# A change to a kernel

A Trainium2 kernel in raw Bass. Each change is traced through the code before it is run; then its result is given, and at the end why.

## The inputs

From the reference program:

~~~python
kernel_name = 'mk_recurrent_d2_jaxref_r8_5f2796'
~~~

The reference program's inputs, by name, type and shape:

~~~text
L0_attn_x: float32 [8, 512, 128]
L0_attn_down_w: float32 [128, 64]
L0_attn_down_b: float32 [64]
L0_attn_up_w: float32 [64, 128]
L0_attn_up_b: float32 [128]
L0_attn_norm1_w: float32 [64]
L0_attn_norm2_w: float32 [128]
L0_attn_qkv1_w: float32 [32, 96]
L0_attn_qkv1_b: float32 [96]
L0_attn_proj1_w: float32 [32, 32]
L0_attn_proj1_b: float32 [32]
L0_attn_rpb1: float32 [19, 8]
L0_attn_qkv2_w: float32 [32, 96]
L0_attn_qkv2_b: float32 [96]
L0_attn_proj2_w: float32 [32, 32]
L0_attn_proj2_b: float32 [32]
L0_attn_rpb2: float32 [39, 8]
L0_attn_ffn_w1: float32 [128, 256]
L0_attn_ffn_b1: float32 [256]
L0_attn_ffn_w2: float32 [256, 128]
L0_attn_ffn_b2: float32 [128]
L0_ffn_gate_w: float32 [8, 128]
L0_ffn_gate_b: float32 [8]
L0_ffn_w1: float32 [8, 256, 128]
L0_ffn_b1: float32 [8, 256]
L0_ffn_w3: float32 [8, 256, 128]
L0_ffn_b3: float32 [8, 256]
L0_ffn_w2: float32 [8, 128, 128]
L0_ffn_b2: float32 [8, 128]
L0_ffn_sw1: float32 [256, 128]
L0_ffn_sb1: float32 [256]
L0_ffn_sw3: float32 [256, 128]
L0_ffn_sb3: float32 [256]
L0_ffn_sw2: float32 [128, 128]
L0_ffn_sb2: float32 [128]
L1_attn_wq: float32 [128, 128]
L1_attn_wk: float32 [128, 128]
L1_attn_wv: float32 [128, 128]
L1_attn_wo: float32 [128, 128]
L1_attn_pope_bias: float32 [16, 8]
L1_ffn_ln_weight: float32 [128]
L1_ffn_router_w: float32 [128, 8]
L1_ffn_w1: float32 [8, 128, 352]
L1_ffn_w3: float32 [8, 128, 352]
L1_ffn_w2: float32 [8, 352, 128]
~~~

## The kernel

This version passes the check below. Parts that the changes do not touch are left out, as marked.

~~~python
from contextlib import ExitStack
import numpy as np
import concourse.bass as bass
from concourse import mybir
F32 = mybir.dt.float32
F32R = mybir.dt.float32r
ALU = mybir.AluOpType
ACT = mybir.ActivationFunctionType
AX = mybir.AxisListType
B, T, D = 8, 512, 128
FIRST = -1
NT = T // 128
E = 8
WIN = (10, 20)
SHIFT = (5, 10)
NWIN = (13, 7)
GRP = (WIN[0] * NWIN[0], WIN[1] * NWIN[1])
PADT = 520
XIT_W = SHIFT[1] + 4 * GRP[1]
CHUNKS = [(1, w, 1) for w in range(NWIN[1])] + [(0, 0, 5), (0, 5, 5), (0, 10, 3)]
CHUNK_AT = {5: (0, 2), 6: (2, 4), 7: (4, 6), 8: (6, 8), 9: (8, 10)}
WEXP_AT = (12, 13)
FRONT = 19
AHEAD = 2
OUT_AT = {4: 0, 8: 1, 12: 2, 16: 3}
TURN_AT = {6: 0, 10: 1, 14: 2, 17: 3}
S_AT = (0, NWIN[0] * WIN[0] ** 2)
S_W = S_AT[1] + NWIN[1] * WIN[1] ** 2
H1, HD1 = 16, 8
FF = 352
FCH = [(0, 128), (128, 128), (256, 96)]
NCH = len(FCH)
V_W = H1 * (HD1 + 1) + 32 - (HD1 + 1)
SMALL = 51
SETUP_H, SETUP_V, SETUP_P, SETUP_A = 4, 13, 41, 2
SETUP_W = SETUP_V + 2
CHUNKS_BY = 28
LEAD = 10
SROWS = 48
LIMIT, ALPHA = 7.0, 1.702
COUNTED = {
    "TensorE":
        "tp tp0 logits gpair lpair y cwt proj up ffn1 ffn2 qk v fh1 fh3 mpair y1 oq mt st pv wo "
        "f_tp down f_logits qkv S",
    "ScalarE":
        "evac evac0 lexp h3g h3l th ys ys1 cwT ppT sqs sqs0 gelu qabs qexp qln v_sb fth ex silu silu0 "
        "f_evac f_lexp qkv_sb wexp0 wexp1",
    "GpSimd":
        "rstd rstd0 lc xb emb_sin acc acc1 pstep f_rstd f_xb wsub1 wpv1",
    "VectorE":
        "stats xn lsub cw cw0 gused lused gg a x1 h h0 layer0 xrh mag "
        "emb_cos hi lo mx m2 fused oe ot out step "
        "f_stats f_xn f_lsub xi_sq xi prod S_sb wmax0 wmax1 wsub0 wsum0 wsum1 wpv0 wout0 wout1",
    "DMA":
        "stacked max_stacked",
    "all":
        "arrived",
}
def plan1():
    pairs, out, c = 2 * H1, [], 0
    for n in range(pairs + 1):
        upto = min(E * NCH, LEAD + (E * NCH - LEAD) * n // CHUNKS_BY)
        while c < upto:
            out.append(("chunk", c))
            if c % NCH == 1 and c > NCH:
                out.append(("down", c // NCH - 1))
            c += 1
            if c == E * NCH:
                out.append(("down", E - 1))
        if n < pairs:
            out.append(("max", n))
    return out
def ff_bank(c, s):
    return (4, 5, 7)[(2 * c + s) % 3]
def build(nc, A):
    ctx = ExitStack()
    with ctx:
        def sb(name, shape, dt=F32):
            return ctx.enter_context(nc.sbuf_tensor(name, shape, dt))
        sem = {n: ctx.enter_context(nc.semaphore(n)) for n in " ".join(COUNTED.values()).split()}
        numbers = sorted(s.num for s in sem.values())
        counted = range(numbers[0], numbers[-1] + 1)
        assert len(counted) == len(numbers)
        released = ctx.enter_context(nc.semaphore("released"))
        seen = ctx.enter_context(nc.semaphore("seen"))
        x_loaded = ctx.enter_context(nc.semaphore("x_loaded"))
        small_loaded = ctx.enter_context(nc.semaphore("small_loaded"))
        w0_loaded = ctx.enter_context(nc.semaphore("w0_loaded"))
        moe_loaded = ctx.enter_context(nc.semaphore("moe_loaded"))
        stage_loaded = ctx.enter_context(nc.semaphore("stage_loaded"))
        zeroed = ctx.enter_context(nc.semaphore("zeroed"))
        setup = ctx.enter_context(nc.semaphore("setup"))
        setup_pool = ctx.enter_context(nc.semaphore("setup_pool"))
        setup_act = ctx.enter_context(nc.semaphore("setup_act"))
        stacked, max_stacked, arrived = sem["stacked"], sem["max_stacked"], sem["arrived"]
        stored = ctx.enter_context(nc.semaphore("stored"))
        IDENT = sb("IDENT", [128, 128])
        HEADSUM = sb("HEADSUM", [128, 128])
        REV = sb("REV", [128, E])
        NHALF = sb("NHALF", [128, NT])
        DOWN = sb("DOWN", [128, 64])
        DOWNB = sb("DOWNB", [128, 64])
        N1W = sb("N1W", [64, 1])
        N2W = sb("N2W", [128, 1])
        WQKV = sb("WQKV", [64, 2, 96])
        QKVB = sb("QKVB", [128, 2, 3])
        PROJ = sb("PROJ", [128, 2, 4, 32])
        PROJB = sb("PROJB", [64, 1])
        UPW = sb("UPW", [64, 128])
        UPB = sb("UPB", [128, 128])
        RPB = [sb(f"RPB{r}", [128, 2 * WIN[r] - 1]) for r in range(2)]
        BIAS = [sb(f"BIAS{r}", [128, WIN[r], WIN[r]]) for r in range(2)]
        MASK = [sb(f"MASK{r}", [128, WIN[r], WIN[r]]) for r in range(2)]
# ... lines 114 to 117 left out
        GATEW = sb("GATEW", [128, E])
        GATEB = sb("GATEB", [128, E])
# ... lines 120 to 124 left out
        WATT = sb("WATT", [128, 4, 128])
        POPEB = sb("POPEB", [128, 1])
        TRIG = sb("TRIG", [128, 4, T])
        PB = sb("PB", [128, 6])
        LNW = sb("LNW", [128, 1])
        ROUTW = sb("ROUTW", [128, E])
        W1H = sb("W1H", [128, E, 2, FF], F32R)
        W1L = sb("W1L", [128, E, 2, FF], F32R)
        W1D = sb("W1D", [128, E, NCH, 128])
        XIN = sb("XIN", [128, NT, 128])
        STAT = sb("STAT", [128, NT, 6])
        MV = sb("MV", [128, NT, 2])
        VAR = sb("VAR", [128, NT])
        RSTD = sb("RSTD", [128, NT])
        SQ = sb("SQ", [128, NT])
        XA = sb("XA", [128, NT, 128])
        XNT = sb("XNT", [128, T])
        XI = sb("XI", [128, NT, 64])
        XIT = sb("XIT", [64, XIT_W])
        QKV = [sb(f"QKV{r}", [128, 3, GRP[r]]) for r in range(2)]
        SC = sb("SC", [128, 4096])
        WM = [sb(f"WM{r}", [128, GRP[r]]) for r in range(2)]
        WO = [sb(f"WO{r}", [128, GRP[r]]) for r in range(2)]
        X1 = sb("X1", [128, NT, 128])
        H = sb("H", [128, NT, 128])
        HT = sb("HT", [128, T])
        G = sb("G", [128, 2, 512])
        S0 = sb("S0", [128, NT, 128])
        RT = sb("RT", [128, 8, NT, E])
        RS = sb("RS", [128, 6, NT])
        CW = sb("CW", [128, NT, E])
        WORK = sb("WORK", [128, 1024 + S_W])
        ACC = sb("ACC", [128, NT, 128])
        XRH = sb("XRH", [128, T], F32R)
        XRL = sb("XRL", [128, T], F32R)
        QS = sb("QS", [128, 8, T], F32R)
        KS = sb("KS", [128, 8, T], F32R)
        V = sb("V", [128, NT, V_W])
        MX = sb("MX", [128, NT, H1])
        DEN = sb("DEN", [128, 4, 16])
        PS = ctx.enter_context(nc.psum_tensor("PS", [128, 8, 512], F32))
        A4 = WORK[:, 0:2048].rearrange("p (c n) -> p c n", c=4)
        A8 = WORK[:, 0:4096].rearrange("p (c n) -> p c n", c=8)
        AA, H3 = A4[:, 0:2, :], A4[:, 2:4, :]
        UL = WORK[:, 2048:4096].rearrange("p (c b n) -> p c b n", c=2, b=2)
        TH = WORK[:, 4096:5120].rearrange("p (c n) -> p c n", c=2)
        WS = WORK[:, 1024:1024 + S_W]
        PPT = HT[0:64, :]
        CWT = XA[0:E].rearrange("p t f -> p (t f)")
        XN = X1
        YS = S0
        EH = SC[:, 0:4 * T].rearrange("p (c n) -> p c n", c=4)
        M2 = G[0:H1]
        EF = UL.rearrange("p a b n -> p (a b) n")
        P = SC[:, 0:4096].rearrange("p (s a n) -> p s a n", s=2, a=4)
        STAGE = SC[:, 0:4 * 2 * FF].rearrange("p (e b f) -> p e b f", e=4, b=2)
        ntok = lambda ap: ap.rearrange("p (t f) -> p t f", t=NT)
        def bc(ap, shape, axis):
            return ap.unsqueeze(axis).to_broadcast(shape)
        def end_pass(eng, i, last=False):
            all_done(eng, i, last)
            eng.sem_inc(arrived, 1)
            eng.wait_ge(released, i + 2)
        def all_done(eng, i, last):
            if i is not FIRST:
                eng.wait_ge(sem["out"], 1)
            if not last:
                eng.wait_ge(sem["layer0"], 1)
        block = ctx.enter_context(nc.Block())
        @block.sync
        def _(sp):
# ... lines 196 to 200 left out
            def small(dst, src):
                sp.dma_start(dst, src).then_inc(small_loaded, 16)
                n[0] += 1
# ... lines 204 to 238 left out
            for c, (f, m) in enumerate(FCH):
                sp.dma_start(W1D[0:m, :, c, :], A["w2"][:, f:f + m, :].rearrange("e f d -> f e d")).then_inc(moe_loaded, 16)
            for half in range(2):
                if half:
# ... lines 243 to 245 left out
                sp.dma_start(STAGE[:, :, 1, :], A["w3"][es].rearrange("e d f -> d e f")).then_inc(stage_loaded, 16)
            def one_pass(i, last):
                if not last:
                    sp.dma_start(XIN[:], x_t[i + 1]).then_inc(x_loaded, 16)
                for part, src in (("hi", EH), ("lo", EF)):
                    sp.wait_ge(sem[part], 1)
                    for dst, first, blocks in ((QS, 0, (0, 0, 1)), (KS, 2, (0, 1, 0))):
                        for r, low in enumerate(blocks):
# ... lines 254 to 260 left out
                for par in range(2):
                    for part in range(2):
                        row = 64 * par + SROWS + part
                        sp.dma_start(QS[row:row + 1, :, :].bitcast(F32),
                                     M2[8 * par:8 * par + 8, part, :]).then_inc(max_stacked, 16)
                sp.wait_ge(sem["out"], 1)
                sp.dma_start(y_t[i], S0[:]).then_inc(stored, 16)
# ... lines 268 to 276 left out
        def _(pe):
            def signal(ins, name):
                ins.then_inc(sem[name], 1)
            def transposes(i, src, rows, bank, name="tp"):
                for t in range(NT):
                    ins = pe.transpose(PS[0:rows, bank, 128 * t:128 * t + 128], src[:, t, :], IDENT[:])
                signal(ins, name)
            def tok_matmul(bank, width, lhs, rhs, name):
                out = PS[:, bank, 0:NT * width].rearrange("p (t f) -> p t f", t=NT)
                for t in range(NT):
                    ins = pe.matmul(out[:, t, :], lhs[:, 128 * t:128 * t + 128], rhs, start=True, stop=True)
                signal(ins, name)
            def expert_pairs(k):
                for pair, ready, used in ((0, "gpair", "gused"), (1, "lpair", "lused")):
                    if k:
                        pe.wait_ge(sem[used], k)
                    for m in range(2):
                        ins = pe.matmul(PS[:, 2 * pair + m, :], W0[:, k, 2 * pair + m, :], XNT[:],
                                        start=True, stop=True)
                    signal(ins, ready)
            def layer0(i):
                for k in range(E + 3):
                    if k <= E and (k or i is FIRST):
                        expert_pairs(k)
                    if k >= 2:
# ... lines 302 to 308 left out
                        for t in range(NT):
                            out = PS[:, 6 + e % 2, 128 * t:128 * t + 128]
                            if shared:
                                pe.matmul(out, CWT[:, 128 * t:128 * t + 128], B0D[:], start=True, stop=False)
                            ins = pe.matmul(out, AA[:, e % 2, 128 * t:128 * t + 128], W0D[:, e, :],
                                            start=not shared, stop=True)
                        signal(ins, "y")
                    tail0(i, k)
# ... lines 317 to 322 left out
            def front(i, n):
                if n == 0:
                    pe.wait_ge(sem["f_xn"], 1)
                    transposes(i, XN, 128, 4, "f_tp")
                if n == 1:
                    pe.wait_ge(sem["f_evac"], 1)
                    for t in range(NT):
                        ins = pe.matmul(PS[:, 5, 256 + E * t:256 + E * t + E], XNT[:, 128 * t:128 * t + 128], GATEW[:],
                                        start=True, stop=True)
                    signal(ins, "f_logits")
                    tok_matmul(5, 64, XNT, DOWN[:], "down")
                if n == 3:
                    pe.wait_ge(sem["xi"], 1)
                    transposes(i, XI, 64, 4, "f_tp")
                if n == 4:
                    pe.wait_ge(sem["f_evac"], 2)
                    pe.wait_ge(sem["f_lsub"], 1)
                    for r in range(2):
                        for g in range(4):
                            for c in range(3):
                                a = SHIFT[r] + g * GRP[r]
                                ins = pe.matmul(PS[32 * g:32 * g + 32, 5 - r, c * GRP[r]:(c + 1) * GRP[r]],
                                                WQKV[:, r, 32 * c:32 * c + 32], XIT[:, a:a + GRP[r]],
                                                start=True, stop=True)
                        signal(ins, "qkv")
                if n - 1 in CHUNK_AT:
                    for c in range(*CHUNK_AT[n - 1]):
                        r, w, m = CHUNKS[c]
                        width = m * WIN[r] ** 2
                        pe.wait_ge(sem["prod"], c + 1)
                        if c >= 2:
                            pe.wait_ge(sem["S_sb"], c - 1)
                        else:
                            pe.wait_ge(sem["qkv_sb"], 2)
                        signal(pe.matmul(PS[:, 4 + c % 2, 0:width], HEADSUM[:], G[:, c % 2, 0:width],
                                         start=True, stop=True), "S")
            def tail0(i, k):
                if k == 1:
                    pe.wait_ge(sem["wout0"], 1)
                    pe.wait_ge(sem["wout1"], 1)
                    for r in range(2):
                        for g in range(4):
                            a = SHIFT[r] + g * GRP[r]
                            n = min(GRP[r], T - a)
                            out = PS[32 * r:32 * r + 32, 4, :]
                            ins = pe.matmul(out[:, a:a + n], PROJ[:, r, g, :], WO[r][:, 0:n], start=True, stop=True)
                        ins = pe.matmul(out[:, 0:SHIFT[r]], PROJ[:, r, 3, :],
                                        WO[r][:, PADT - a:PADT - a + SHIFT[r]], start=True, stop=True)
                    signal(ins, "proj")
                if k == 2:
                    pe.wait_ge(sem["ppT"], 1)
                    if i is not FIRST:
                        pe.wait_ge(sem["out"], 1)
                    tok_matmul(5, 128, PPT, UPW[:], "up")
                    pe.wait_ge(sem["cw0"], 1)
                    for t in range(NT):
                        ins = pe.transpose(PS[0:E, 7, 128 * t:128 * t + 128], CW[:, t, :], IDENT[:])
                    signal(ins, "cwt")
                if k == 5:
                    pe.wait_ge(sem["h0"], 1)
                    transposes(i, H, 128, 4, "tp0")
                if k == 6:
                    pe.wait_ge(sem["evac0"], 1)
                    for c in range(2):
                        signal(pe.matmul(PS[:, 5 - c, :], FW1[:, 128 * c:128 * c + 128], HT[:],
                                         start=True, stop=True), "ffn1")
            def scores_for_max(i, h, half):
                n = 2 * h + half
                if n >= 2:
                    pe.wait_ge(sem["mx"], n - 1)
                rows = slice(64 * (h % 2), 64 * (h % 2) + SROWS)
                for s in range(2):
                    t = 2 * half + s
                    ins = pe.matmul(PS[:, 2 * half + s, :], QS[rows, h // 2, 128 * t:128 * t + 128],
                                    KS[rows, h // 2, :], start=True, stop=True)
                signal(ins, "mpair")
            def ff_pair(i, c):
                e, (f, m) = c // NCH, FCH[c % NCH]
                for s in range(2):
                    if s == 0 and c >= 2:
                        pe.wait_ge(sem["fused"], c - 1)
                    if s == 1 and c:
                        pe.wait_ge(sem["fth"], c)
                    for n, (w, x) in enumerate(((W1H, XRH), (W1H, XRL), (W1L, XRH))):
                        ins = pe.matmul(PS[0:m, ff_bank(c, s), :], w[:, e, s, f:f + m], x[:], start=n == 0, stop=n == 2)
                    signal(ins, ("fh1", "fh3")[s])
            def ff_down(i, e):
                pe.wait_ge(sem["fused"], NCH * (e + 1))
                if e:
                    pe.wait_ge(sem["ys1"], e)
                for c, (f, m) in enumerate(FCH):
                    for t in range(NT):
                        ins = pe.matmul(PS[:, 6, 128 * t:128 * t + 128],
                                        A8[0:m, (NCH * e + c) % 8, 128 * t:128 * t + 128], W1D[0:m, e, c, :],
                                        start=c == 0 and t == 0, stop=c == NCH - 1 and t == NT - 1,
                                        skip_group_check=True)
                signal(ins, "y1")
            def layer1(i, last):
                pe.wait_ge(sem["xn"], 1)
                transposes(i, X1, 128, 0)
                pe.wait_ge(sem["evac"], 1)
                for n in range(2):
                    signal(pe.matmul(PS[:, 2 + n, :], WATT[:, n, :], XNT[:], start=True, stop=True), "qk")
                tok_matmul(0, 128, XNT, WATT[:, 2, :], "v")
                pe.wait_ge(sem["h"], 1)
                transposes(i, H, 128, 1)
                pe.wait_ge(sem["evac"], 2)
                tok_matmul(6, E, HT, ROUTW[:], "logits")
                pe.wait_ge(sem["xrh"], 2)
                for what, n in plan1():
                    if what == "chunk":
                        ff_pair(i, n)
                    elif what == "down":
                        if n == 0:
                            pe.wait_ge(sem["lsub"], 1)
                        ff_down(i, n)
                    else:
                        if n == 0:
# ... lines 441 to 443 left out
                pe.wait_ge(sem["mx"], 32)
                pe.wait_ge(sem["fused"], E * NCH)
                for t in range(NT):
                    ins = pe.transpose(PS[0:H1, 7, 128 * t:128 * t + 128], MX[:, t, :], IDENT[:])
                signal(ins, "mt")
                if not last:
                    for n in range(AHEAD):
                        front(i, n)
                pe.wait_ge(max_stacked, 16 * 4)
                for n in range(4 * NT + 2):
                    if n < 4 * NT:
                        k = n % NT
                        for half in range(2):
                            if n:
                                pe.wait_ge(sem["ex"], 2 * n - 1 + half)
                            for a in range(2 * half, 2 * half + 2):
                                h = n // NT * 4 + a
                                rows = slice(64 * (h % 2), 64 * (h % 2) + SROWS + 2)
                                ins = pe.matmul(PS[:, a, :], KS[rows, h // 2, 128 * k:128 * k + 128],
                                                QS[rows, h // 2, :], start=True, stop=True)
                            signal(ins, "st")
                    if 1 <= n <= 4 * NT:
# ... lines 466 to 469 left out
                        if n == 5:
                            pe.wait_ge(sem["ys1"], E)
                        if g >= 2 and k == 0:
                            pe.wait_ge(sem["ot"], g - 1)
                        for a in range(4):
# ... lines 475 to 478 left out
                    if n in TURN_AT:
# ... lines 480 to 484 left out
                        signal(ins, "oq")
                    if not last:
                        front(i, n + AHEAD)
                if not last:
                    expert_pairs(0)
                pe.wait_ge(sem["ot"], 4)
# ... lines 491 to 500 left out
            end_pass(pe, FIRST)
            pe.wait_ge(moe_loaded, 16 * NCH)
            pe.wait_ge(setup, SETUP_W)
            with pe.Fori(0, B - 1) as i:
                layer1(i, False)
                layer0(i)
                end_pass(pe, i)
            layer1(B - 1, True)
            end_pass(pe, B - 1, True)
        @block.scalar
        def _(act):
            def go(name, *a, **k):
                act.activation(*a, **k).then_inc(sem[name], 1)
# ... lines 514 to 518 left out
            def layer0(i):
                act.wait_ge(sem["wout0"], 1)
                act.wait_ge(sem["wout1"], 1)
                for k in range(E + 3):
                    if k <= E:
                        for s, (ready, used, done) in enumerate((("gpair", "gused", "h3g"), ("lpair", "lused", "h3l"))):
                            act.wait_ge(sem[ready], k + 1)
                            if k:
                                act.wait_ge(sem[used], k)
                            go(done, H3[:, s, :], PS[:, 2 * s + 1, :], ACT.Identity, bias=B0[:, k, 2 * s + 1:2 * s + 2])
                        act.wait_ge(sem["gg"], k + 1)
                        if k >= 2:
                            act.wait_ge(sem["a"], k - 1)
                        go("th", TH[:, k % 2, :], UL[:, k % 2, 0, :], ACT.Silu, scale=ALPHA)
                    if k >= 2:
# ... lines 534 to 537 left out
                        if e:
                            act.wait_ge(sem["acc"], e)
                        weighted(6 + e % 2, "ys", CW[:, :, e:e + 1] if e < E else None)
                    tail0(i, k)
                act.wait_ge(sem["acc"], E + 1)
                go("silu0", TH[:, 0, :], ACC[:].rearrange("p t f -> p (t f)"), ACT.Tanh, scale=0.5)
            def weighted(bank, name, gate):
                for t in range(NT):
                    ins = act.activation(YS[:, t, :], PS[:, bank, 128 * t:128 * t + 128], ACT.Copy,
                                         scale=1.0 / ALPHA if gate is None else gate[:, t, :])
                ins.then_inc(sem[name], 1)
            def front(i, n):
                if n == 0:
                    act.wait_ge(sem["f_tp"], 1)
                    go("f_evac", XNT[:], PS[:, 4, :], ACT.Copy)
                if n == 2:
                    act.wait_ge(sem["f_lsub"], 1)
                    go("f_lexp", RT[:, 1], RT[:, 0], ACT.Exp)
                if n == 3:
                    act.wait_ge(sem["f_tp"], 2)
                    act.activation(XIT[:, 0:T], PS[0:64, 4, :], ACT.Copy, scale=N1W[:, 0:1])
                    go("f_evac", XIT[:, PADT:PADT + SHIFT[1]], PS[0:64, 4, 0:SHIFT[1]], ACT.Copy, scale=N1W[:, 0:1])
                if n == 4:
                    for r in range(2):
                        act.wait_ge(sem["qkv"], r + 1)
                        for c in range(3):
                            ins = act.activation(QKV[r][:, c, :], PS[:, 5 - r, c * GRP[r]:(c + 1) * GRP[r]],
                                                 ACT.Identity, bias=QKVB[:, r, c:c + 1], scale=0.5 if c == 0 else 1.0)
                        ins.then_inc(sem["qkv_sb"], 1)
                if n in WEXP_AT:
                    r = WEXP_AT.index(n)
                    act.wait_ge(sem[f"wsub{r}"], 1)
                    s = WS[:, S_AT[r]:S_AT[r] + GRP[r] * WIN[r]]
                    go(f"wexp{r}", s, s, ACT.Exp)
            def tail0(i, k):
                if k == 1:
                    act.wait_ge(sem["proj"], 1)
                    if i is not FIRST:
                        act.wait_ge(sem["wo"], 1)
                    go("ppT", PPT, PS[0:64, 4, :], ACT.Identity, bias=PROJB[:, 0:1])
                if k == 2:
                    act.wait_ge(sem["cwt"], 1)
                    if i is not FIRST:
                        act.wait_ge(sem["out"], 1)
                    go("cwT", CWT, PS[0:E, 7, :], ACT.Copy, scale=ALPHA ** 2)
# ... lines 583 to 592 left out
            def square_sums(name):
                for t in range(NT):
                    ins = act.activation(H[:, t, :], X1[:, t, :], ACT.Square, accum_out=SQ[:, t:t + 1])
                ins.then_inc(sem[name], 1)
            def layer1(i, last):
                act.wait_ge(sem["xn"], 1)
                square_sums("sqs")
                act.wait_ge(sem["tp"], 1)
                go("evac", XNT[:], PS[:, 0, :], ACT.Copy)
                for n in range(2):
                    act.wait_ge(sem["qk"], n + 1)
                    go("qabs", AA[:, n, :], PS[:, 2 + n, :], ACT.Abs)
                act.wait_ge(sem["tp"], 2)
                go("evac", HT[:], PS[:, 1, :], ACT.Copy, scale=LNW[:, 0:1])
                for n in range(2):
                    act.wait_ge(sem["qabs"], n + 1)
                    go("qexp", AA[:, n, :], AA[:, n, :], ACT.Exp, scale=-1.0)
                act.wait_ge(sem["lsub"], 1)
                go("lexp", RT[:, 1], RT[:, 0], ACT.Exp)
                for n in range(2):
                    act.wait_ge(sem["qexp"], n + 1)
                    go("qln", AA[:, n, :], AA[:, n, :], ACT.Ln, bias=1.0)
                act.wait_ge(sem["v"], 1)
                heads = V[:, :, 0:H1 * (HD1 + 1)].rearrange("p t (h d) -> p t h d", h=H1)
                go("v_sb", heads[:, :, :, 0:HD1], PS[:, 0, :].rearrange("p (t h d) -> p t h d", t=NT, h=H1), ACT.Copy)
                for what, n in plan1():
                    if what == "chunk":
                        m = FCH[n % NCH][1]
                        act.wait_ge(sem["fh1"], n + 1)
                        if n >= 2:
                            act.wait_ge(sem["fused"], n - 1)
                        go("fth", TH[0:m, n % 2, :], PS[0:m, ff_bank(n, 0), :], ACT.Silu)
                    elif what == "down":
                        act.wait_ge(sem["y1"], n + 1)
                        if n == 0:
                            act.wait_ge(sem["cw"], 1)
                        if n:
                            act.wait_ge(sem["acc1"], n)
                        weighted(6, "ys1", CW[:, :, n:n + 1])
                if not last:
                    for n in range(AHEAD):
                        front(i, n)
                for n in range(4 * NT):
                    for half in range(2):
                        act.wait_ge(sem["st"], 2 * n + half + 1)
                        if n >= 2:
                            act.wait_ge(sem["pv"], n - 1)
                        go("ex", P[:, n % 2, 2 * half:2 * half + 2, :], PS[:, 2 * half:2 * half + 2, :], ACT.Exp,
                           scale=HD1 ** -0.5)
                    if not last:
                        front(i, n + AHEAD)
                act.wait_ge(sem["tp"], 3)
                go("evac", HT[:], PS[:, 7, :], ACT.Copy)
                act.wait_ge(sem["acc1"], E)
                go("silu", G[:, 0, :], ACC[:].rearrange("p t f -> p (t f)"), ACT.Tanh, scale=0.5)
            for n in range(FRONT):
                front(FIRST, n)
# ... lines 650 to 655 left out
            with act.Fori(0, B - 1) as i:
                layer1(i, False)
                layer0(i)
                end_pass(act, i)
            layer1(B - 1, True)
            end_pass(act, B - 1, True)
        @block.gpsimd
        def _(pool):
            n = [0]
            def init(ins):
                n[0] += 1
                ins.then_inc(setup_pool, 1)
                pool.wait_ge(setup_pool, n[0])
# ... lines 669 to 689 left out
            pool.wait_ge(setup, SETUP_V)
            done = {}
            def go(name, ins):
                done[name] = done.get(name, 0) + 1
                ins.then_inc(sem[name], 1)
                pool.wait_ge(sem[name], done[name])
            def rsqrt(i, src, scale, eps, name="rstd"):
                go("pstep", pool.tensor_scalar(VAR[:], src, scale, eps, ALU.mult, ALU.add))
                go(name, pool.tensor_tensor(RSTD[:], VAR[:], NHALF[:], ALU.pow))
            def layernorm_front(i):
                pool.wait_ge(sem["f_stats"], 1)
                rsqrt(i, MV[:, :, 1], 1.0, 1e-5, "f_rstd")
            def front(i):
                pool.wait_ge(sem["f_tp"], 1)
                go("f_xb", pool.tensor_tensor(X1[:], XN[:], bc(UPB[:], [128, NT, 128], 1), ALU.add))
                pool.wait_ge(sem["xi_sq"], 1)
                rsqrt(i, SQ[:], 1.0 / 64, 1e-6, "f_rstd")
                w = WIN[1]
                s = WS[:, S_AT[1]:S_AT[1] + GRP[1] * w].rearrange("p (n k) -> p n k", k=w)
                pool.wait_ge(sem["wmax1"], 1)
                go("wsub1", pool.tensor_tensor(s, s, bc(WM[1][:], [128, GRP[1], w], 2), ALU.subtract))
                pool.wait_ge(sem["wexp1"], 1)
                pool.wait_ge(sem["wsum1"], 1)
                s = s.rearrange("p (w q) k -> p w q k", q=w)
                v = QKV[1][:, 2, :].rearrange("p (w k) -> p w k", k=w)
                go("wpv1", pool.tensor_tensor(s, s, bc(v, [128, NWIN[1], w, w], 2), ALU.mult))
            def layer0(i):
                for k in range(E + 3):
                    if k <= E:
                        v = UL[:, k % 2, 1, :]
                        pool.wait_ge(sem["lused"], k + 1)
                        go("lc", pool.tensor_scalar(v, v, LIMIT, -LIMIT, ALU.min, ALU.max))
                    if k >= 2:
                        e = k - 2
# ... lines 724 to 726 left out
                        else:
                            if i is not FIRST:
                                pool.wait_ge(sem["out"], 1)
                            go("acc", pool.tensor_tensor(ACC[:], YS[:], bc(SB0D[:], [128, NT, 128], 1), ALU.add))
                    if k == 3:
                        pool.wait_ge(sem["sqs0"], 1)
                        rsqrt(i, SQ[:], 1.0 / 128, 1e-6, "rstd0")
                    if k == 5:
                        pool.wait_ge(sem["h0"], 1)
                        go("xb", pool.tensor_tensor(X1[:], X1[:], bc(FB2[:], [128, NT, 128], 1), ALU.add))
            def layer1(i, last):
                pool.wait_ge(sem["stats"], 1)
                rsqrt(i, MV[:, :, 1], 1.0, 1e-5)
                pool.wait_ge(sem["sqs"], 1)
                rsqrt(i, SQ[:], 1.0 / 128, 1e-5)
                for n in range(2):
                    pool.wait_ge(sem["mag"], n + 1)
                    go("emb_sin", pool.tensor_tensor(EF[:, 2 * n + 1, :], H3[:, n, :], TRIG[:, 2 * n + 1, :], ALU.mult))
                for e in range(E):
                    pool.wait_ge(sem["ys1"], e + 1)
                    if e:
                        go("acc1", pool.tensor_tensor(ACC[:], YS[:], ACC[:], ALU.add))
                    else:
                        go("acc1", pool.tensor_copy(ACC[:], YS[:]))
                    if e == 4 and not last:
                        layernorm_front(i)
                if not last:
                    front(i)
            def close(i, last=False):
                all_done(pool, i, last)
                pool.wait_ge(arrived, 4)
                pool.sem_clear(counted)
                pool.sem_inc(released, 1)
                done.clear()
            layernorm_front(FIRST)
            front(FIRST)
            layer0(FIRST)
            close(FIRST)
            with pool.Fori(0, B - 1) as i:
                layer1(i, False)
                layer0(i)
                close(i)
            layer1(B - 1, True)
            close(B - 1, True)
        @block.vector
        def _(dve):
            count = [0]
            def go(name, ins):
                ins.then_inc(sem[name], 1)
            def step(i, ins):
                count[0] += 1
                ins.then_inc(sem["step"], 1)
                dve.wait_ge(sem["step"], count[0])
            n = [0]
            def init(ins):
                n[0] += 1
                ins.then_inc(setup, 1)
                dve.wait_ge(setup, n[0])
            dve.wait_ge(small_loaded, 16 * SMALL)
            pi = float(np.pi)
            init(dve.tensor_scalar(PB[:, 0:1], POPEB[:], 0.0, -2.0 * pi, ALU.min, ALU.max))
            init(dve.tensor_scalar(PB[:, 1:2], PB[:, 0:1], pi, 0.5, ALU.add, ALU.mult))
            init(dve.scalar_tensor_tensor(PB[:, 2:3], PB[:, 1:2], -1.0, PB[:, 1:2], ALU.mult, ALU.min))
            init(dve.tensor_scalar(PB[:, 2:3], PB[:, 2:3], pi / 2, None, ALU.add))
            assert n[0] == SETUP_H
# ... lines 792 to 795 left out
            init(dve.tensor_scalar(PB[:, 2:3], PB[:, 0:1], -1.0, None, ALU.mult))
            for m, (first, second) in enumerate(((0, 0), (1, 2))):
                init(dve.tensor_scalar(TRIG[:, 2 + m, :], TRIG[:, m, :], PB[:, 1:2], None, ALU.mult))
                init(dve.scalar_tensor_tensor(TRIG[:, 2 + m, :], TRIG[:, 1 - m, :], PB[:, second:second + 1],
# ... lines 800 to 816 left out
            def routing_logits(i, pre, logits):
                dve.wait_ge(sem[pre + "logits"], 1)
                step(i, dve.tensor_reduce(RS[:, 0], logits, AX.X, ALU.max))
                go(pre + "lsub", dve.tensor_tensor(RT[:, 0], logits, bc(RS[:, 0], [128, NT, E], 2), ALU.subtract))
            def routing(i, name, biased, scale):
                routing_scores(i, biased)
                for pick in range(2):
                    routing_pick(i, biased, pick)
                routing_weights(i, name, scale)
            def routing_scores(i, biased):
                s4 = [128, NT, E]
                step(i, dve.tensor_reduce(RS[:, 1], RT[:, 1], AX.X, ALU.add))
                step(i, dve.reciprocal(RS[:, 2], RS[:, 1]))
                step(i, dve.tensor_tensor(RT[:, 1], RT[:, 1], bc(RS[:, 2], s4, 2), ALU.mult))
                if biased:
                    step(i, dve.tensor_tensor(RT[:, 2], RT[:, 1], bc(GATEB[:], s4, 1), ALU.add))
            def routing_pick(i, biased, pick):
                s4 = [128, NT, E]
                key = 5 if pick else 2 if biased else 1
                hot = RT[:, 3 + pick]
                step(i, dve.tensor_reduce(RS[:, 3], RT[:, key], AX.X, ALU.max))
                step(i, dve.tensor_tensor(hot, RT[:, key], bc(RS[:, 3], s4, 2), ALU.is_equal))
                step(i, dve.tensor_tensor(hot, hot, bc(REV[:], s4, 1), ALU.mult))
                step(i, dve.tensor_reduce(RS[:, 3], hot, AX.X, ALU.max))
                step(i, dve.tensor_tensor(hot, hot, bc(RS[:, 3], s4, 2), ALU.is_equal))
                if pick == 0:
                    step(i, dve.scalar_tensor_tensor(RT[:, 5], hot, -1e30, RT[:, key], ALU.mult, ALU.add))
            def routing_weights(i, name, scale):
                step(i, dve.tensor_tensor(RT[:, 6], RT[:, 3], RT[:, 4], ALU.add))
                go(name, dve.scalar_tensor_tensor(CW[:], RT[:, 6], scale, RT[:, 1], ALU.mult, ALU.mult))
                dve.wait_ge(sem[name], 1)
            def layer0(i):
                for k in range(E + 3):
                    if k <= E:
                        for s, (pair, h3, used) in enumerate((("gpair", "h3g", "gused"), ("lpair", "h3l", "lused"))):
                            dve.wait_ge(sem[pair], k + 1)
                            dve.wait_ge(sem[h3], k + 1)
# ... lines 854 to 858 left out
                        u = UL[:, k % 2, 0, :]
                        go("gg", dve.tensor_scalar(u, u, LIMIT, None, ALU.min))
                    if 1 <= k <= E + 1:
                        e = k - 1
# ... lines 863 to 877 left out
                dve.wait_ge(sem["layer0"], 1)
            def layernorm_front(i):
                dve.wait_ge(x_loaded, 16 * (i + 2))
                layernorm(i, "f_", XIN, XN)
            def window_scores(r):
                return WS[:, S_AT[r]:S_AT[r] + GRP[r] * WIN[r]].rearrange("p (n k) -> p n k", k=WIN[r])
            def window_max(i, r):
                w, lastw = WIN[r], (PADT // WIN[r] - 1) % NWIN[r]
                s = WS[96:128, S_AT[r] + lastw * w * w:S_AT[r] + (lastw + 1) * w * w]
                step(i, dve.tensor_tensor(s, s, MASK[r][96:128].rearrange("p q k -> p (q k)"), ALU.add))
                go(f"wmax{r}", dve.tensor_reduce(WM[r][:], window_scores(r), AX.X, ALU.max))
            def window_sum(i, r):
                dve.wait_ge(sem[f"wexp{r}"], 1)
                go(f"wsum{r}", dve.tensor_reduce(WM[r][:], window_scores(r), AX.X, ALU.add))
                dve.wait_ge(sem[f"wsum{r}"], 1)
                step(i, dve.reciprocal(WM[r][:], WM[r][:]))
            def window_out(i, r):
                dve.wait_ge(sem[f"wpv{r}"], 1)
                step(i, dve.tensor_reduce(WO[r][:], window_scores(r), AX.X, ALU.add))
                go(f"wout{r}", dve.tensor_tensor(WO[r][:], WO[r][:], WM[r][:], ALU.mult))
            def front(i, n):
                if n == 1:
                    dve.wait_ge(sem["down"], 1)
                    square = HT[:, 0:NT * 64].rearrange("p (t f) -> p t f", t=NT)
                    step(i, dve.tensor_tensor(XI[:], ntok(PS[:, 5, 0:256]), bc(DOWNB[:], [128, NT, 64], 1), ALU.add))
                    step(i, dve.tensor_tensor(square, XI[:], XI[:], ALU.mult))
                    go("xi_sq", dve.tensor_reduce(SQ[:], square, AX.X, ALU.add))
                    routing_logits(i, "f_", ntok(PS[:, 5, 256:256 + NT * E]))
                if n == 2:
                    dve.wait_ge(sem["f_rstd"], 2)
                    go("xi", dve.tensor_tensor(XI[:], XI[:], bc(RSTD[:], [128, NT, 64], 2), ALU.mult))
                if n in CHUNK_AT or n - 2 in CHUNK_AT:
                    if n == min(CHUNK_AT):
                        dve.wait_ge(sem["qkv_sb"], 2)
                        if i is not FIRST:
                            dve.wait_ge(max_stacked, 16 * 4)
                    for c in range(*CHUNK_AT.get(n - 2, (0, 0))):
                        r, w, m = CHUNKS[c]
                        a = WIN[r] ** 2
                        dve.wait_ge(sem["S"], c + 1)
                        dst = WS[:, S_AT[r] + w * a:S_AT[r] + (w + m) * a].rearrange("p (w a) -> p w a", w=m)
                        src = PS[:, 4 + c % 2, 0:m * a].rearrange("p (w a) -> p w a", w=m)
                        bias = BIAS[r][:].rearrange("p q k -> p (q k)")
                        go("S_sb", dve.tensor_tensor(dst, src, bc(bias, [128, m, a], 1), ALU.add))
                        dve.wait_ge(sem["S_sb"], c + 1)
                    for c in range(*CHUNK_AT.get(n, (0, 0))):
                        r, w, m = CHUNKS[c]
                        q, kk = (QKV[r][:, j, :].rearrange("p (w q) -> p w q", q=WIN[r])[:, w:w + m] for j in range(2))
                        full = [128, m, WIN[r], WIN[r]]
                        if c >= 2:
                            dve.wait_ge(sem["S"], c - 1)
                        dst = G[:, c % 2, 0:m * WIN[r] ** 2].rearrange("p (w q k) -> p w q k", w=m, q=WIN[r])
                        go("prod", dve.tensor_tensor(dst, bc(q, full, 3), bc(kk, full, 2), ALU.mult))
                if n == 10:
                    window_max(i, 1)
                if n == 11:
                    window_max(i, 0)
                    dve.wait_ge(sem["wmax0"], 1)
                    s = window_scores(0)
                    go("wsub0", dve.tensor_tensor(s, s, bc(WM[0][:], [128, GRP[0], WIN[0]], 2), ALU.subtract))
                if n == 13:
                    window_sum(i, 0)
                    s = window_scores(0).rearrange("p (w q) k -> p w q k", q=WIN[0])
                    v = QKV[0][:, 2, :].rearrange("p (w k) -> p w k", k=WIN[0])
                    go("wpv0", dve.tensor_tensor(s, s, bc(v, [128, NWIN[0], WIN[0], WIN[0]], 2), ALU.mult))
                    window_out(i, 0)
                if n == 14:
                    window_sum(i, 1)
                if n == 18:
                    window_out(i, 1)
            def tail0(i, k):
                if k == 0:
                    dve.wait_ge(sem["f_lexp"], 1)
                    if i is not FIRST:
                        dve.wait_ge(sem["ys1"], E)
                    routing(i, "cw0", True, 1.0 / ALPHA)
                if k == 2:
                    dve.wait_ge(sem["up"], 1)
                    go("x1", dve.tensor_tensor(X1[:], ntok(PS[:, 5, :]), X1[:], ALU.add))
                if k == 4:
                    dve.wait_ge(sem["x1"], 1)
                    dve.wait_ge(sem["rstd0"], 1)
                    go("h0", dve.tensor_tensor(H[:], X1[:], bc(RSTD[:], [128, NT, 128], 2), ALU.mult))
            def chunk(i, c):
                m = FCH[c % NCH][1]
                th = TH[0:m, c % 2, :]
                dve.wait_ge(sem["fh3"], c + 1)
                dve.wait_ge(sem["fth"], c + 1)
                if c == 4:
                    dve.wait_ge(stacked, 16 * 24)
                if c >= 8:
                    dve.wait_ge(sem["y1"], (c - 8) // NCH + 1)
                go("fused", dve.tensor_tensor(A8[0:m, c % 8, :], PS[0:m, ff_bank(c, 1), :], th, ALU.mult))
            def row_max(i, h, half):
                dve.wait_ge(sem["mpair"], 2 * h + half + 1)
                go("mx", dve.tensor_reduce(MX[:, 2 * half:2 * half + 2, 8 * (h % 2) + h // 2], PS[:, 2 * half:2 * half + 2, :], AX.X, ALU.max))
            def layer1(i, last):
                layernorm(i, "", XA, X1)
                dve.wait_ge(sem["xn"], 1)
                dve.wait_ge(sem["rstd"], 2)
                go("h", dve.tensor_tensor(H[:], X1[:], bc(RSTD[:], [128, NT, 128], 2), ALU.mult))
                dve.wait_ge(sem["evac"], 2)
                go("xrh", dve.tensor_copy(XRH[:], HT[:]))
                dve.wait_ge(sem["xrh"], 1)
                go("xrh", dve.tensor_tensor(XRL[:], HT[:], XRH[:].bitcast(F32), ALU.subtract))
                routing_logits(i, "", ntok(PS[:, 6, 0:NT * E]))
                for n in range(2):
                    dve.wait_ge(sem["qln"], n + 1)
                    go("mag", dve.scalar_tensor_tensor(H3[:, n, :], PS[:, 2 + n, :], 0.0, AA[:, n, :], ALU.max, ALU.add))
                for n in range(2):
                    dve.wait_ge(sem["mag"], n + 1)
                    go("emb_cos", dve.tensor_tensor(EF[:, 2 * n, :], H3[:, n, :], TRIG[:, 2 * n, :], ALU.mult))
                for what, n in plan1():
                    if what == "chunk":
                        chunk(i, n)
                        if n == 0:
                            dve.wait_ge(sem["emb_cos"], 2)
                            dve.wait_ge(sem["emb_sin"], 2)
                            go("hi", dve.tensor_copy(EH.bitcast(F32R), EF))
                        if n == 1:
                            dve.wait_ge(sem["hi"], 1)
                            go("lo", dve.tensor_tensor(EF, EF, EH, ALU.subtract))
                        if n == 2:
                            dve.wait_ge(sem["lexp"], 1)
                            routing_scores(i, False)
                            routing_pick(i, False, 0)
                        if n == 3:
                            routing_pick(i, False, 1)
                            routing_weights(i, "cw", 1.0)
                    elif what == "max":
                        row_max(i, n // 2, n % 2)
                        if n == 24 and not last:
                            layernorm_front(i)
                dve.wait_ge(sem["mt"], 1)
                go("m2", dve.tensor_scalar(M2[:, 0, :].bitcast(F32R), PS[0:H1, 7, :], -1.0, None, ALU.mult))
                dve.wait_ge(sem["m2"], 1)
                go("m2", dve.scalar_tensor_tensor(M2[:, 1, :].bitcast(F32R), PS[0:H1, 7, :], -1.0, M2[:, 0, :],
                                                  ALU.mult, ALU.subtract))
                if not last:
                    for n in range(AHEAD):
                        front(i, n)
                for n in range(4 * NT + 2):
                    if not last:
                        front(i, n + AHEAD)
                    if n in OUT_AT:
                        g = OUT_AT[n]
                        dve.wait_ge(sem["pv"], NT * (g + 1))
                        if g == 0:
                            dve.wait_ge(sem["y1"], E)
                        if g >= 2:
                            dve.wait_ge(sem["oq"], g - 1)
                        go("oe", dve.tensor_copy(A4[:, g % 2, :], PS[:, 7 - g % 2, :]))
                    if n in TURN_AT:
                        g = TURN_AT[n]
                        dve.wait_ge(sem["oq"], g + 1)
                        o = PS[:, 7 - g % 2, :].rearrange("p (t a r) -> p t a r", t=NT, a=4)
                        den = DEN[:, g, :].rearrange("p (t a) -> p t a", t=NT)
                        step(i, dve.reciprocal(den, o[:, :, :, HD1]))
                        dst = H[:].rearrange("p t (h d) -> p t h d", h=H1)[:, :, 4 * g:4 * g + 4]
                        go("ot", dve.tensor_tensor(dst, o[:, :, :, 0:HD1], bc(den, [128, NT, 4, HD1], 3), ALU.mult))
                dve.wait_ge(sem["silu"], 1)
                step(i, dve.scalar_tensor_tensor(ACC[:], ntok(G[:, 0, :]), 1.0, ACC[:], ALU.add, ALU.mult))
                dve.wait_ge(sem["wo"], 1)
                step(i, dve.scalar_tensor_tensor(ACC[:], ACC[:], 0.5, ntok(PS[:, 5, :]), ALU.mult, ALU.mult))
                go("out", dve.tensor_tensor(S0[:], ACC[:], XA[:], ALU.add))
            layernorm_front(FIRST)
            for n_front in range(FRONT):
                front(FIRST, n_front)
# ... lines 1046 to 1057 left out
            count[0] = 0
            layer1(B - 1, True)
            end_pass(dve, B - 1, True)
def kernel(**inputs):
    import concourse.bacc as bacc
# ... lines 1063 to 1079 left out
    arrays = {
# ... lines 1081 to 1083 left out
        "rev": np.tile(np.arange(E, 0, -1, dtype=np.float32), (128, 1)),
# ... lines 1085 to 1098 left out
    ins, aps = {}, {}
    for n, a in arrays.items():
        ins[f"in_{n}"] = dense(a)
        aps[n] = nc.dram_tensor(f"in_{n}", a.shape, mybir.dt.from_np(a.dtype), kind="ExternalInput").ap()
    aps["y"] = nc.dram_tensor("out_y", (B * T, D), F32, kind="ExternalOutput").ap()
    build(nc, aps)
    r = run_bass_kernel_spmd(nc, [ins], core_ids=[0])
    return r.results[0]["out_y"].reshape(B, T, D)
~~~

## The check

Each version is built for the chip and then run in the instruction-level simulator with its race detector on. The run must end, and the outputs must be finite and agree with the reference within bounds. A version can fail by a data race, a semaphore race, a deadlock, NaN or inf, wrong values, a read of memory that it has not written, or a refusal by the build. The simulator fills memory that was never written with NaN and refuses most reads of bytes that still belong to an earlier tile.

## Change 1, to the kernel above

~~~diff
--- before.py
+++ after.py
@@ -34,8 +34,10 @@
 SMALL = 51
 SETUP_H, SETUP_V, SETUP_P, SETUP_A = 4, 13, 41, 2
 SETUP_W = SETUP_V + 2
-CHUNKS_BY = 28
-LEAD = 10
+ITEMS = {"c": "chunk", "d": "down", "m": "max"}
+FRONT_AFTER = 5
+LEAD = "cccdcdcdcd"
+PATTERN = "cmdcmmd"
 SROWS = 48
 LIMIT, ALPHA = 7.0, 1.702
 COUNTED = {
@@ -57,19 +59,24 @@
         "arrived",
 }
 def plan1():
-    pairs, out, c = 2 * H1, [], 0
-    for n in range(pairs + 1):
-        upto = min(E * NCH, LEAD + (E * NCH - LEAD) * n // CHUNKS_BY)
-        while c < upto:
-            out.append(("chunk", c))
-            if c % NCH == 1 and c > NCH:
-                out.append(("down", c // NCH - 1))
-            c += 1
-            if c == E * NCH:
-                out.append(("down", E - 1))
-        if n < pairs:
-            out.append(("max", n))
+    out, done = [], {"chunk": 0, "down": 0, "max": 0}
+    limit = {"chunk": E * NCH, "down": E * NCH, "max": 2 * H1}
+    def emit(what):
+        if done[what] < limit[what] and (what != "down" or done["chunk"] > done["down"]):
+            out.append((what, done[what]))
+            done[what] += 1
+    for what in LEAD:
+        emit(ITEMS[what])
+    while done != limit:
+        for what in PATTERN:
+            emit(ITEMS[what])
     return out
+def maxima_first(plan):
+    plan = list(plan)
+    for n in range(len(plan) - 1):
+        if plan[n][0] == "chunk" and plan[n + 1][0] == "max":
+            plan[n], plan[n + 1] = plan[n + 1], plan[n]
+    return plan
 def ff_bank(c, s):
     return (4, 5, 7)[(2 * c + s) % 3]
 def build(nc, A):
@@ -406,16 +413,17 @@
                     for n, (w, x) in enumerate(((W1H, XRH), (W1H, XRL), (W1L, XRH))):
                         ins = pe.matmul(PS[0:m, ff_bank(c, s), :], w[:, e, s, f:f + m], x[:], start=n == 0, stop=n == 2)
                     signal(ins, ("fh1", "fh3")[s])
-            def ff_down(i, e):
-                pe.wait_ge(sem["fused"], NCH * (e + 1))
-                if e:
+            def ff_down(i, part):
+                e, c = divmod(part, NCH)
+                m = FCH[c][1]
+                pe.wait_ge(sem["fused"], part + 1)
+                if e and c == 0:
                     pe.wait_ge(sem["ys1"], e)
-                for c, (f, m) in enumerate(FCH):
-                    for t in range(NT):
-                        ins = pe.matmul(PS[:, 6, 128 * t:128 * t + 128],
-                                        A8[0:m, (NCH * e + c) % 8, 128 * t:128 * t + 128], W1D[0:m, e, c, :],
-                                        start=c == 0 and t == 0, stop=c == NCH - 1 and t == NT - 1,
-                                        skip_group_check=True)
+                for t in range(NT):
+                    ins = pe.matmul(PS[:, 6, 128 * t:128 * t + 128],
+                                    A8[0:m, part % 8, 128 * t:128 * t + 128], W1D[0:m, e, c, :],
+                                    start=c == 0 and t == 0, stop=c == NCH - 1 and t == NT - 1,
+                                    skip_group_check=True)
                 signal(ins, "y1")
             def layer1(i, last):
                 pe.wait_ge(sem["xn"], 1)
@@ -622,13 +630,14 @@
                         if n >= 2:
                             act.wait_ge(sem["fused"], n - 1)
                         go("fth", TH[0:m, n % 2, :], PS[0:m, ff_bank(n, 0), :], ACT.Silu)
-                    elif what == "down":
+                    elif what == "down" and n % NCH == NCH - 1:
+                        e = n // NCH
                         act.wait_ge(sem["y1"], n + 1)
-                        if n == 0:
+                        if e == 0:
                             act.wait_ge(sem["cw"], 1)
-                        if n:
-                            act.wait_ge(sem["acc1"], n)
-                        weighted(6, "ys1", CW[:, :, n:n + 1])
+                        if e:
+                            act.wait_ge(sem["acc1"], e)
+                        weighted(6, "ys1", CW[:, :, e:e + 1])
                 if not last:
                     for n in range(AHEAD):
                         front(i, n)
@@ -748,7 +757,7 @@
                         go("acc1", pool.tensor_tensor(ACC[:], YS[:], ACC[:], ALU.add))
                     else:
                         go("acc1", pool.tensor_copy(ACC[:], YS[:]))
-                    if e == 4 and not last:
+                    if e == FRONT_AFTER and not last:
                         layernorm_front(i)
                 if not last:
                     front(i)
@@ -966,7 +975,7 @@
                 if c == 4:
                     dve.wait_ge(stacked, 16 * 24)
                 if c >= 8:
-                    dve.wait_ge(sem["y1"], (c - 8) // NCH + 1)
+                    dve.wait_ge(sem["y1"], c - 7)
                 go("fused", dve.tensor_tensor(A8[0:m, c % 8, :], PS[0:m, ff_bank(c, 1), :], th, ALU.mult))
             def row_max(i, h, half):
                 dve.wait_ge(sem["mpair"], 2 * h + half + 1)
@@ -987,7 +996,7 @@
                 for n in range(2):
                     dve.wait_ge(sem["mag"], n + 1)
                     go("emb_cos", dve.tensor_tensor(EF[:, 2 * n, :], H3[:, n, :], TRIG[:, 2 * n, :], ALU.mult))
-                for what, n in plan1():
+                for what, n in maxima_first(plan1()):
                     if what == "chunk":
                         chunk(i, n)
                         if n == 0:
@@ -1006,8 +1015,8 @@
                             routing_weights(i, "cw", 1.0)
                     elif what == "max":
                         row_max(i, n // 2, n % 2)
-                        if n == 24 and not last:
-                            layernorm_front(i)
+                    elif n == NCH * FRONT_AFTER + NCH - 1 and not last:
+                        layernorm_front(i)
                 dve.wait_ge(sem["mt"], 1)
                 go("m2", dve.tensor_scalar(M2[:, 0, :].bitcast(F32R), PS[0:H1, 7, :], -1.0, None, ALU.mult))
                 dve.wait_ge(sem["m2"], 1)
@@ -1023,7 +1032,7 @@
                         g = OUT_AT[n]
                         dve.wait_ge(sem["pv"], NT * (g + 1))
                         if g == 0:
-                            dve.wait_ge(sem["y1"], E)
+                            dve.wait_ge(sem["y1"], E * NCH)
                         if g >= 2:
                             dve.wait_ge(sem["oq"], g - 1)
                         go("oe", dve.tensor_copy(A4[:, g % 2, :], PS[:, 7 - g % 2, :]))
~~~

### Trace

1. Hunks in order.
- Constants: `CHUNKS_BY` and the integer `LEAD` go. `ITEMS`, `FRONT_AFTER = 5`, the string `LEAD` and `PATTERN` arrive.
- `plan1`: downs become 24 items (one per expert and part), interleaved by pattern. `maxima_first` is new.
- PE `ff_down(i, part)`: one part per call, PSUM bank 6, A8 slot `part % 8`, semaphores fused, ys1, y1 (now up to 24).
- ACT: `weighted` only at the third part. It touches y1, cw, acc1, YS and bank 6.
- Pool: `layernorm_front` moves from e == 4 to e == 5.
- DVE: chunk waits `c - 7` on y1. The plan is reordered, `layernorm_front` runs at down 17, and the `oe` wait becomes 24.

2. Plan by hand. The lead gives c0 c1 c2 d0 c3 d1 c4 d2 c5 d3. Round k of the pattern gives c(6+2k), m(3k), d(4+2k), c(7+2k), m(3k+1), m(3k+2), d(5+2k). Round 8 emits c22 m24 d20 c23 m25 m26 d21. Round 9 has no chunks: m27 d22 m28 m29 d23. Round 10 emits m30 m31. `done` then equals `limit` (24, 24, 32), so the loop ends. The condition `done["chunk"] > done["down"]` never blocks a down before its limit: at d3, 6 > 3. Every down therefore follows its chunk.

3. `maxima_first` swaps in place while moving forward. c6 m0 becomes m0 c6. For c7 m1 m2, the chunk is carried past both, giving m1 m2 c7. A down stops it. Chunks keep their order among themselves, and so do maxima, so the counts `c + 1` and `2 * h + half + 1` stay true.

4. Does DVE's m before c make a cycle? DVE m0 waits mpair 1. PE issues m0 after c6, whose waits are fused >= 5 and fth >= 6. DVE has fused chunks 0 to 5 before m0. ACT's fth for n = 5 needs fh1 6 and fused 4.
Middle, k = 5: PE c17 waits fused >= 16 and fth >= 17. DVE has done c16 (fused 17) before m16. PE m17 waits mx >= 16, that is m15, which DVE finished. No wait points forward.
Last: m31 waits mx >= 30, and m29 is done.

5. The start of the plan. PE d0 waits lsub 1 (kept under `if n == 0`) and fused 1. c3 waits fused >= 2, d1 fused 2, c4 fused >= 3 and fth >= 4, d2 fused 3. ACT runs fth0 to fth4, then at d2 waits y1 >= 3 and cw 1. cw comes after DVE chunk 3 and the two picks, which need lexp, issued by ACT before its loop. PE d3 waits fused 4 and ys1 >= 1. DVE chunk 4 needs fth 5, already issued by ACT, and stacked 16*24, which rests on hi and lo from DVE after chunks 0 and 1. This part is clear of a cycle.

6. Max 0 now comes after seven chunks instead of ten. Are QS and KS stacked by then? The lines before the first max on PE are left out. PE c6 waits fused >= 5, and DVE chunk 4 waited `stacked, 16 * 24` before that increment, so the copies have landed. Banks 0 to 3: `v_sb` precedes every `fth` on ACT, whose queue is strict FIFO by the Trainium skill's PSUM page. The `mag` operations reading banks 2 and 3 are waited on through `dve.wait_ge(sem["mag"], n + 1)` before chunk 0. The banks are free.

7. A8 slots. Chunk c overwrites slot c % 8, last read by part c - 8, whose y1 count is c - 7. Chunk 8 waits 1, chunk 15 waits 8, chunk 23 waits 16. PE down c - 8 lies well earlier in the plan. Part p reads slot p % 8 after fused p + 1. The rows match: `m = FCH[c][1]` with part % 3 equals the chunk's m. Slots 4 to 7 alias EF, and chunk 4's stacked wait covers them. Slots 2 and 3 alias H3, and DVE waits emb_cos 2 and emb_sin 2 after chunk 0, before chunk 2.

8. Chunk banks with a later DVE chunk. `ff_bank(c, 0)` is the bank of (c - 2, s = 1), held by fused >= c - 1. `ff_bank(c, 1)` is that of (c - 1, s = 0), held by fth >= c. TH slot n % 2 is held by fused >= n - 1. None of these waits assumes a DVE order between maxima and chunks.

9. Bank 6 accumulation is now split. `start` is true only at c == 0, t == 0. By the Trainium skill's PSUM page this clears the bits over that bank; later columns overwrite where clear, and parts 1 and 2 add. Does an interleaved chunk or max matmul with start=True clear those bits? They write banks 4, 5, 7 and 0 to 3, and the clearing reaches only the bank written. So the partial sum survives. Part 3e waits ys1 >= e before the new start. ACT reads bank 6 only after y1 >= 3e + 3, and PE does not write it again until ys1 e + 1. No bank collision follows. The logits in bank 6 are consumed under lsub.

10. YS and ACC. ACT weighted e waits acc1 >= e. Pool waits ys1 e + 1 and adds. CW column e is right in `CW[:, :, e:e + 1]`. The counts of ys1 and acc1 still end at 8, as `ys1, E` and `acc1, E` expect.

11. `layernorm_front` pairing. DVE reaches d17 in round 6, after m18, m19, m20, c19. Pool meets it at e == 5, after ys1 6 and its own acc1 6. ys1 6 needs y1 >= 18: PE d17 needs fused 18, and DVE has fused 20. PE m20 before it needs mx >= 19, which is m18. ACT's weighted 5 needs acc1 5, earlier on Pool. ACT's weighted 6 needs acc1 6, issued before Pool waits for f_stats. Weighted 7 needs acc1 7, which comes after f_stats, but nothing DVE needs to reach f_stats depends on it, and Pool gives f_rstd before it. DVE stalling for f_rstd therefore closes no cycle. The body of `layernorm` is left out.

12. Overwrites in `layernorm_front`: XN is X1, read by PE transposes (before evac 1), by ACT `sqs` (before rstd 2), and by DVE's `h`. DVE waited evac 2 and rstd 2. RSTD is rewritten by Pool after f_stats, behind the `h` read: PE waited h before its transposes, and evac 2 depends on that. Moving the call does not loosen these. In the last pass both sides skip it.

13. Tail. The `oe` at g == 0 writes A4 slot 0 after y1 >= 24, and 24 is the final count. S_sb writes WS first at front index 7, which is loop n = 5, after that wait at n = 4. PE's bank 7 transposes wait mx 32 and fused 24, and bank 6 reuse waits ys1 8. The printed y1 waits are all updated. All y1 increments come from PE alone, and clearing stays behind `arrived`.

14. Weighing. No fault was found. The riskiest new access is the split accumulation in bank 6 with its A8 slots reused part by part. It is closed by `dve.wait_ge(sem["y1"], c - 7)` and the ys1 wait at `c == 0`. What remains is unseen lines that could still use an old y1 count. The forecast is a pass.

Verdict before the run: it passes the check (chance of passing: 91 in 100).

### Result

The version passed the check.

## Why change 1 passed

A near version deadlocked:

~~~text
DeadlockException: Deadlock detected!
simulate(): machine quiescent with 49 timeline(s) still parked — deadlock:
  core 0 I-159: parked on SemWait { wait: SyncWait { sync_type: semaphore, id: 184, ant_name: Some("m2"), wait_mode: sem_ge_imm, wait_value: Some(2), wait_reg: None }, receive_overhead_ns: 0 }
  core 0 I-2314: parked on SemWait { wait: SyncWait { sync_type: semaphore, id: 159, ant_name: Some("acc1"), wait_mode: sem_ge_imm, wait_value: Some(6), wait_reg: None }, receive_overhead_ns: 8 }
[cut]
~~~

From that version to this one:

~~~diff
--- before.py
+++ after.py
@@ -36,6 +36,7 @@
 SETUP_W = SETUP_V + 2
 ITEMS = {"c": "chunk", "d": "down", "m": "max"}
-LEAD = "cccdcdcdcdcdc"
-PATTERN = "mcdmcdmmcd"
+FRONT_AFTER = 5
+LEAD = "cccdcdcdcd"
+PATTERN = "cmdcmmd"
 SROWS = 48
 LIMIT, ALPHA = 7.0, 1.702
@@ -71,4 +72,10 @@
             emit(ITEMS[what])
     return out
+def maxima_first(plan):
+    plan = list(plan)
+    for n in range(len(plan) - 1):
+        if plan[n][0] == "chunk" and plan[n + 1][0] == "max":
+            plan[n], plan[n + 1] = plan[n + 1], plan[n]
+    return plan
 def ff_bank(c, s):
     return (4, 5, 7)[(2 * c + s) % 3]
@@ -751,5 +758,5 @@
                     else:
                         go("acc1", pool.tensor_copy(ACC[:], YS[:]))
-                    if e == 4 and not last:
+                    if e == FRONT_AFTER and not last:
                         layernorm_front(i)
                 if not last:
@@ -990,5 +997,5 @@
                     dve.wait_ge(sem["mag"], n + 1)
                     go("emb_cos", dve.tensor_tensor(EF[:, 2 * n, :], H3[:, n, :], TRIG[:, 2 * n, :], ALU.mult))
-                for what, n in plan1():
+                for what, n in maxima_first(plan1()):
                     if what == "chunk":
                         chunk(i, n)
@@ -1009,6 +1016,6 @@
                     elif what == "max":
                         row_max(i, n // 2, n % 2)
-                        if n == 24 and not last:
-                            layernorm_front(i)
+                    elif n == NCH * FRONT_AFTER + NCH - 1 and not last:
+                        layernorm_front(i)
                 dve.wait_ge(sem["mt"], 1)
                 go("m2", dve.tensor_scalar(M2[:, 0, :].bitcast(F32R), PS[0:H1, 7, :], -1.0, None, ALU.mult))
~~~

The risky place is where `layernorm_front` is paired across DVE and Pool. Pool stops there for `f_stats`, which DVE raises, while PE waits on `ys1` and ACT on `acc1`.

In the near version Pool stops after `acc1` 5 (`e == 4`), and DVE joins only after max 24. Its plan puts d21 before m22, so before m24. d21 begins expert 7, so PE waits for `ys1` 7. ACT's `weighted` for expert 6 waits for `acc1` 6, which Pool gives only after `f_stats`. DVE cannot reach `f_stats`, because `row_max` 24 needs `mpair` 25, and PE signals that only after d21. The printed wait on `acc1` 6 is ACT's link. The other links come from the code, as the message is cut. The `m2` wait is likely only downstream.

Here `e == FRONT_AFTER` lets Pool add `acc1` 6 first. `elif n == NCH * FRONT_AFTER + NCH - 1` puts DVE's call at d17, which needs maxima only up to m20. PE's first wait for `ys1` 7 is again d21, now after m26. It needs only `acc1` 6, given before Pool stops. `acc1` 7 comes after the stop, but nothing DVE needs to reach `f_stats` depends on it. The rule is from the code: no engine may stop for a signal whose producer needs that engine's later work.

On a chip. No chip run of this version is shown, and a pass in the simulator leaves that open.

The trace in hindsight. The forecast was right. Step 11 decided it: it found that `acc1` 6 is "issued before Pool waits for f_stats", which is the count on which the near version parked. It did not spell out that PE's d21 waits for `ys1` 7, the link that closes the near version's cycle. The plan of step 2, the slot counts of step 7 and the waits of steps 4 and 5 recount correctly. Steps 6, 11 and 12 touch lines left out: the code before the first max on PE and the body of `layernorm`. The pass settles those doubts for the simulator only.

To carry over. When a static plan is reordered and a cross-engine call is tied to an item in it, follow the waits of every item placed before that call, and check that none needs work which another engine does only after its own side of the call.
